# A change to a kernel

A Trainium2 kernel in raw Bass. Each change is traced through the code before it is run; then its result is given, and at the end why.

## The inputs

From the reference program:

~~~python
kernel_name = 'mk_seq_preln_d1_jaxref_r8_7ce3b1'
~~~

The reference program's inputs, by name, type and shape:

~~~text
L0_attn_x: float32 [4, 1024, 128]
L0_attn_Wqkv: float32 [128, 384]
L0_attn_Wout: float32 [128, 128]
L0_ffn_group_centroids: float32 [8, 128]
L0_ffn_expert_centroids: float32 [32, 128]
L0_ffn_bias: float32 [32]
L0_ffn_wg: float32 [32, 128, 256]
L0_ffn_wu: float32 [32, 128, 256]
L0_ffn_wd: float32 [32, 256, 128]
L0_ffn_sg: float32 [128, 256]
L0_ffn_su: float32 [128, 256]
L0_ffn_sd: float32 [256, 128]
~~~

## The kernel

This version passes the check below. Parts that the changes do not touch are left out, as marked.

~~~python
from collections import namedtuple
from contextlib import ExitStack
import concourse.bass as bass
from concourse import mybir
F32 = mybir.dt.float32
F32R = mybir.dt.float32r
BF16 = mybir.dt.bfloat16
U32 = mybir.dt.uint32
ALU = mybir.AluOpType
ACT = mybir.ActivationFunctionType
AX = mybir.AxisListType
P = 128
H, DH, WIN = 16, 8, 64
HALF = DH // 2
STRIP = 64
NS = P // STRIP
NG = H // NS
# ... lines 18 to 21 left out
PW = 2 * P
NX = 4
NU = PW // P * H // 4
NEG = -1e30
NE, NGR, TOPG, TOPK = 32, 8, 4, 4
EPG = NE // NGR
FF = 256
EPS = 1e-5
# ... lines 30 to 32 left out
def constants(N, T):
# ... lines 34 to 45 left out
    fields = {
# ... lines 47 to 54 left out
        "first": np.tile(np.arange(NE) * (cap // P), (P, 1)),
# ... lines 56 to 60 left out
    at, where = 0, {}
# ... lines 62 to 65 left out
def block_kernel(nc, x, w_qkv, w_out, group_c, expert_c, bias, w_g, w_u, w_d, s_g, s_u, s_d, const, out, where, cap):
    BT, T, D = x.shape
    N = BT * T
    NT = N // P
# ... lines 70 to 72 left out
    ROW = D + 2
    OOB = float(1 << 20)
    QK_SCALE = float(DH) ** -0.5
    CH = cap // 2
    TAB = where["cos"][0]
# ... lines 78 to 83 stand in the diff
    NFILL = 4
    assert all(n * ST >= PW * k for k, n in enumerate(FILL_ROWS[:3])) and cap <= 3 * PW
    assert D == P and cap % P == 0 and NT % 2 == 0 and H * DH == D and T % PW == 0 and T // PW == NX
    x_v = x.rearrange("b (t p) d -> p (b t) d", p=P)
    out_v = out.rearrange("b (t p) d -> p (b t) d", p=P)
    slots_d = nc.dram_tensor("expert_slots", [NSLOT, ROW], F32, kind="Internal").ap()
    pairs_d = nc.dram_tensor("pair_results", [N * TOPK, D], F32, kind="Internal").ap()
    q_d = nc.dram_tensor("rotated_queries", [NP, NPART, DH, NS, NG * PW], BF16, kind="Internal").ap()
    k_d = nc.dram_tensor("rotated_keys", [NP, NPART, DH, NS, NG * (WIN + PW)], BF16, kind="Internal").ap()
    slots_v = slots_d.rearrange("(e p j) c -> e p (j c)", p=P, j=ST)
    pairs_v = pairs_d.rearrange("(p t k) d -> t p (k d)", p=P, k=TOPK)
    with ExitStack() as ctx:
        def sb(name, shape, dt=F32, stack=None):
            return (stack or ctx).enter_context(nc.sbuf_tensor(name, shape, dt))
# ... lines 98 to 101 left out
        x_all = sb("x_all", [P, NT, D])
        xT_all = sb("xT_all", [P, WIN + N])
        xfT_all = xT_all[:, WIN:WIN + N]
        cst = sb("cst", [P, TAB])
        def field(name):
            at, n = where[name]
            return cst[:, at:at + n]
        ident = field("ident")
        numbers = field("numbers")
        pair = field("pair")
        wqkv = sb("wqkv", [P, 3 * D])
        wp = sb("wp", [P, 2, D])
        wsw = sb("wsw", [P, 2, D])
        wout = sb("wout", [P, D])
# ... lines 116 to 120 left out
        pick = sb("pick", [P, NG, P], BF16)
        mT = sb("mT", [P, PW], BF16)
        cent = sb("cent", [NGR + NE, D])
        cent_sq = sb("cent_sq", [NGR + NE, D])
# ... lines 125 to 140 stand in the diff
        rr = sb("rr", [P, 2, PW])
        r1 = sb("r1", [P, 2, PW])
        parts = sb("parts", [P, 2, 3, 2, WIN + PW], BF16)
        tabs = sb("tabs", [P, 2, T])
        mx = sb("mx", [P, 2, NS, NG])
        mp = sb("mp", [P, 2, NS, STRIP], BF16)
        pvT = sb("pvT", [P, 2, 512])
        rec = sb("rec", [P, 2, H])
        on = sb("on", [P, 2, D])
        oT = sb("oT", [P, PW])
        xfe = sb("xfe", [P, NB, 2, TOPK, ROW])
        sc = sb("sc", [P, 2, NGR + NE])
# ... lines 153 to 156 left out
        geq = sb("geq", [P, 2, NGR, TOPG])
        gsel = sb("gsel", [P, 2, NGR])
        gpen = sb("gpen", [P, 2, NGR])
# ... lines 160 to 170 left out
        sidx = sb("sidx", [P, NB, 2, TOPK], U32)
        sgw = sb("sgw", [P, FF])
        suw = sb("suw", [P, FF])
        sdw = sb("sdw", [P, 2, D])
        wgu = sb("wgu", [P, 2, 2, FF])
        wdn = sb("wdn", [P, 2, 2, D])
        fill = sb("fill", [P, ST, ROW])
        zero = sb("zero", [P, TOPK * D])
# ... lines 179 to 181 left out
        with ExitStack() as attention_only:
            qS = sb("qS", [P, NX, NG, PW], BF16, attention_only)
            kS = sb("kS", [P, NX, NG, WIN + PW], BF16, attention_only)
            pt = sb("pt", [P, NU, 512], F32, attention_only)
            vals = sb("vals", [P, 2, 2, 2, H, 32], F32, attention_only)
        wgu_parts = sb("wgu_parts", [P, 2, 2, 2, FF], F32R)
        xgT_parts = sb("xgT_parts", [P, 2, 2, cap], F32R)
        hact = sb("hact", [P, 2, 2, cap])
        sact = sb("sact", [P, 2, 2, 512])
# ... lines 191 to 201 stand in the diff
        S = namedtuple("Semaphores", names)(*[sem(n) for n in names])
        strips = [sem(f"strips{b}") for b in range(NX)]
        filled = [sem(f"filled{b}") for b in range(len(FILL_ROWS) - 1)]
        dispatched = [sem(f"dispatched{b}") for b in range(NB)]
# ... lines 206 to 210 left out
        def wait(eng, s, value):
            if not (isinstance(value, int) and value < 1):
                eng.wait_ge(s, value)
        def hold(eng):
            eng.nop(nofuse=True)
# ... lines 216 to 233 left out
                step(tile_of(m // 2, m % 2) if m < end else None,
                     tile_of((m - 1) // 2, (m - 1) % 2) if m > start else None)
        block = ctx.enter_context(nc.Block())
        @block.sync
# ... lines 238 to 247 stand in the diff
            def load_wdn(e, c):
                sp.dma_start(wdn[:, c], w_d[e].rearrange("(h p) n -> p h n", p=P)).then_inc(wdn_arrived[c], 16)
            def load_slots(e, c):
                sp.dma_start(xg[:, c].rearrange("p j c -> p (j c)"), slots_v[e]).then_inc(xg_arrived[c], 16)
            def zero_pairs():
                per = NT // NZERO
                for i in range(NZERO):
                    sp.dma_start(pairs_d.rearrange("(p t k) d -> p t (k d)", p=P, k=TOPK)[:, i * per:(i + 1) * per],
                                 zero[:, :].unsqueeze(1).broadcast_to([P, per, TOPK * D])).then_inc(S.zeroed, 16)
            def fill_slots(part, first, last):
                per = NE // NFILL
                lo, hi = FILL_ROWS[part:part + 2]
                for i in range(first, last):
                    sp.dma_start(slots_v[i * per:(i + 1) * per, lo:hi].rearrange("e p c -> p e c"),
                                 fill[lo:hi, :, :].rearrange("p j c -> p (j c)").unsqueeze(1)
                                 .broadcast_to([hi - lo, per, ST * ROW])).then_inc(filled[part], 16)
            def write_part(m, a):
                for w, (to, (first, step, count), lead) in enumerate(((q_d, Q_SLOTS[a], WIN), (k_d, K_SLOTS[a], 0))):
                    if w and a == 0:
                        sp.wait_ge(S.key_lead, m + 1)
                    rows = to[m, first:first + step * (count - 1) + 1:step].rearrange("n d s (g t) -> (d s g) n t", g=NG)
                    sp.dma_start(rows, parts[:, m % 2, a, w, lead:].unsqueeze(1)
                                 .broadcast_to([P, count, WIN + PW - lead])).then_inc(S.qk_written, 16)
            sp.wait_ge(S.fill_done, 3)
            fill_slots(0, 0, 2)
            sp.wait_ge(S.strip_fill, 2)
            for m in range(NP):
                sp.wait_ge(S.split_hi, m + 1)
                write_part(m, 0)
                sp.wait_ge(S.split_mid, m + 1)
                write_part(m, 1)
                sp.wait_ge(S.split_lo, m + 1)
                write_part(m, 2)
                wait(sp, S.p2_scores, NU * (m - NX + 1))
                sp.wait_ge(S.qk_written, 16 * 6 * (m + 1))
                for strip, given in ((qS, q_d), (kS, k_d)):
                    for s in range(NS):
                        sp.dma_start(strip[STRIP * s:STRIP * s + PEN_ROW, m % NX].rearrange("p g t -> p (g t)"),
                                     given[m, :, :, s].rearrange("r d t -> (r d) t")).then_inc(strips[m % NX], 16)
                if m < 2:
                    fill_slots(0, 2 + m, 3 + m)
                elif m < 2 * len(FILL_ROWS) - 2:
                    fill_slots(m // 2, m % 2 * 2, m % 2 * 2 + 2)
                if m == NX:
                    sp.dma_start(sgw[:, :], s_g).then_inc(S.w_loaded, 16)
                    sp.dma_start(suw[:, :], s_u).then_inc(S.w_loaded, 16)
                    sp.dma_start(sdw[:, :, :], s_d.rearrange("(c p) n -> p c n", c=2)).then_inc(S.w_loaded, 16)
# ... lines 295 to 297 left out
            sp.wait_ge(S.zero_done, 1)
            zero_pairs()
            for b in range(NB):
                sp.wait_ge(dispatched[b], 16 * 2 * TOPK * len(range(b, NP, NB)))
            for e in range(2):
                load_slots(e, e)
            def reload(e, c):
                sp.wait_ge(S.xgT_done, 2 * (e - 1))
                sp.wait_ge(S.ypair_ready, e - 1)
                load_slots(e, c)
                sp.wait_ge(S.wgu_lo, e - 1)
                load_wgu(e, c)
            def reload_down(e, c):
                sp.wait_ge(S.down_done, e - 1)
# ... lines 312 to 320 left out
            for b in range(2):
                sp.wait_ge(y_sent[b], 16 * ST * (NE // 2))
            sp.wait_ge(S.zeroed, 16 * NZERO)
            pairs_in = pairs_d.rearrange("(p t k) d -> p t (k d)", p=P, k=TOPK)
            def load_results(q):
                c = q % (NR // 2)
                sp.dma_start(results[c].rearrange("p t k d -> p (t k d)"),
# ... lines 328 to 330 left out
            for q in range(NR // 2, NT // 2):
                sp.wait_ge(S.comb_step, CSTEPS * (q - NR // 2 + 1))
                load_results(q)
        @block.gpsimd
# ... lines 335 to 347 stand in the diff
                    g.indirect_dma_start(
                        out=slots_d, out_offset=bass.IndirectOffsetOnAxis(ap=sidx[:, m % NB, j, k:k + 1], axis=0),
                        in_=xfe[:, m % NB, j, k, :], in_offset=None, bounds_check=NSLOT - 1,
                        oob_is_err=False).then_inc(dispatched[m % NB], 16)
                def paced(maxima_done):
# ... lines 353 to 373 stand in the diff
                    if z is not None:
                        pool.wait_ge(S.pos_read, z + 1)
                        hold(pool)
                    dispatch(y, 1, 1)
                    paced(4)
                    dispatch(y, 1, 2)
                    if f is not None:
# ... lines 381 to 392 stand in the diff
                    hold(pool)
# ... lines 394 to 400 stand in the diff
                        pool.wait_ge(S.xn_ready, 2 * n + 2)
                        hold(pool)
                    dispatch(z, 0, 2)
                    paced(8)
                    dispatch(z, 0, 3)
                    if p is None:
# ... lines 407 to 415 stand in the diff
                pool.wait_ge(S.yidx_ready, e + 1)
                for j in range(ST):
                    if j == 3 and more:
                        pool.wait_ge(S.h_mul, 4 * e + 8)
                    pool.wait_ge(S.y_evac, ST * e + (j + 1))
                    hold(pool)
                    g.indirect_dma_start(
                        out=pairs_d, out_offset=bass.IndirectOffsetOnAxis(ap=yidx[:, c, j:j + 1], axis=0),
                        in_=yout[:, c, j, :], in_offset=None, bounds_check=N * TOPK - 1,
# ... lines 425 to 431 left out
        def _(act):
            a = nc.scalar
            act.dma_start(wqkv[:, :], w_qkv).then_inc(S.wqkv_loaded, 16)
            act.dma_start(cent[0:NGR, :], group_c).then_inc(S.cent_loaded, 16)
            act.dma_start(cent[NGR:NGR + NE, :], expert_c).then_inc(S.cent_loaded, 16)
            act.dma_start(wout[:, :], w_out).then_inc(S.attn_w_loaded, 16)
            act.dma_start(bias_b[:, :], bias.rearrange("(o e) -> o e", o=1).broadcast_to([P, NE]))\
               .then_inc(S.attn_w_loaded, 16)
            act.wait_ge(S.cent_loaded, 32)
            a.activation(cent_sq[:, :], cent[:, :], ACT.Square, accum_out=cent_n[:, 0:1]).then_inc(S.cent_sum, 1)
            act.wait_ge(S.const_loaded, 16)
            a.copy(vals[:, :, :, :, :, :].rearrange("p x j b h c -> p (x j b h c)"),
                   field("zero").broadcast_to([P, 2 * 2 * 2 * H * 32])).then_inc(S.vals_zero, 1)
            def step(n, f, p, s, w, r, z):
                def exponentials(j, c):
                    if s is not None:
                        wait(act, S.pv_done, 2 * (s - 1) + (j + 1))
                        for st in range(NS):
                            u = 4 * j + NS * c + st
                            act.wait_ge(S.p2_scores, NU * s + (u + 1))
                            a.activation(pt[:, u], bank[2 + st][:, :], ACT.Exp, scale=QK_SCALE).then_inc(S.exp_done, 1)
                def values_out(m, j):
                    if m is not None:
                        act.wait_ge(S.pv_done, 2 * m + (j + 1))
                        wait(act, S.pvT_done, 2 * m - 1 + j)
                        a.copy(pvT[:, j], bank[6][:, :]).then_inc(S.pv_evac, 1)
                def middle():
                    if f is not None:
                        act.wait_ge(S.split_rest, f + 1)
                        a.copy(parts[:, f % 2, 1, :, WIN:], r1[:, :, :]).then_inc(S.split_mid, 1)
                values_out(w, 1)
# ... lines 463 to 469 stand in the diff
                    for j in range(2):
                        a.activation(ex4[:, j], ed4[:, j], ACT.Exp, accum_out=exs[:, j:j + 1]).then_inc(S.gate_exp, 1)
                exponentials(0, 1)
                if w is not None:
                    act.wait_ge(S.oT_done, w + 1)
                    a.copy(oT[:, :], bank[7][:, 0:PW]).then_inc(S.oT_evac, 1)
                if f is not None:
                    lead = parts[:, f % 2, :, 1, 0:WIN]
                    wait(act, S.qk_written, 16 * 6 * (f - 1))
                    if f % NX:
                        act.wait_ge(S.split_lo, f)
                        a.copy(lead, parts[:, 1 - f % 2, :, 1, PW:]).then_inc(S.key_lead, 1)
                    else:
                        a.copy(lead, field("zero").unsqueeze(2).broadcast_to([P, 3, WIN])).then_inc(S.key_lead, 1)
                    act.wait_ge(S.rope_sum, f + 1)
                    wait(act, S.qk_written, 16 * 6 * (f - 1))
                    a.copy(parts[:, f % 2, 0, :, WIN:], rr[:, :, :]).then_inc(S.split_hi, 1)
# ... lines 487 to 496 stand in the diff
                values_out(s, 0)
                if r is not None:
                    act.wait_ge(S.xfT_done, r + 1)
                    a.copy(xfT_all[:, r * PW:(r + 1) * PW], bank[5][:, 0:PW]).then_inc(S.xfT_evac, 1)
                exponentials(1, 0)
                if p is not None:
                    act.wait_ge(S.v_done, p + 1)
                    if p == 0:
                        act.wait_ge(S.vals_zero, 1)
                        act.wait_ge(S.fills, 3)
                    wait(act, S.pv_done, 2 * (p - 1))
                    new = bank[4][:, 0:PW].rearrange("p (j h d) -> p j h d", j=2, h=H)
                    b = p % 2
                    a.copy(vals[:, b, :, 1, :, 0:DH], new).then_inc(S.v_evac, 1)
                    a.copy(vals[WIN:P, b, :, 0, :, 0:DH], new[0:WIN]).then_inc(S.v_evac, 1)
                    a.copy(vals[0:WIN, b, 1, 0, :, 0:DH], new[WIN:P, 0]).then_inc(S.v_evac, 1)
                    if p:
                        act.wait_ge(S.v_evac, 3 * p)
                        a.copy(vals[0:WIN, b, 0, 0, :, 0:DH], vals[WIN:P, 1 - b, 1, 1, :, 0:DH]).then_inc(S.v_prev, 1)
                if s is not None:
                    middle()
                if f == 1:
                    a.copy(pick[:, :, :], field("head_rows").unsqueeze(2).broadcast_to([P, NG, P])).then_inc(S.pick_cast, 1)
# ... lines 520 to 532 left out
            def expert_step(en, e, ed):
# ... lines 534 to 545 left out
                if ed is not None:
# ... lines 547 to 550 left out
                    for j in range(ST):
                        a.activation(yout[:, ed.b, j], bank[6 + j // 4][:, j % 4 * D:(j % 4 + 1) * D], ACT.Copy,
                                     scale=ypair[:, ed.b, j, 1:2]).then_inc(S.y_evac, 1)
# ... lines 554 to 562 left out
        def _(pe):
# ... lines 564 to 566 left out
            def step(n, f, p, s, w, r, z):
                def first_scores(j, c):
# ... lines 569 to 583 left out
                    for i in range(4):
                        for st in range(NS):
                            rows = slice(STRIP * st, STRIP * (st + 1))
                            for hb in range(2):
                                at = j * P + hb * WIN
                                last = mm(bank[st][hb * WIN:(hb + 1) * WIN, i * P:(i + 1) * P],
# ... lines 590 to 594 left out
                def second_scores(j, c):
# ... lines 596 to 613 left out
                    for i in range(4):
                        for hb in range(2):
                            for st in range(NS):
                                rows = slice(STRIP * st, STRIP * (st + 1))
                                at = j * P + hb * WIN
                                last = mm(bank[2 + st][:, i * P + hb * WIN:i * P + (hb + 1) * WIN],
# ... lines 620 to 624 left out
                def weighted_values(m, j, c):
# ... lines 626 to 629 left out
                    for i in range(0, 4, 2):
                        for hb in range(2):
                            for ii in (i, i + 1):
                                for st in range(NS):
# ... lines 634 to 636 left out
                                    last = mm(bank[6][32 * (h % 4):32 * (h % 4 + 1), to:to + WIN],
# ... lines 638 to 641 left out
                def norm_turned():
# ... lines 643 to 646 left out
                    for j in range(2):
                        last = nc.tensor.transpose(bank[5][:, j * P:(j + 1) * P], xn[:, j], ident)
                    last.then_inc(S.xnT_done, 1)
                def projection_swapped():
# ... lines 651 to 653 left out
                    for c in range(2):
                        last = mm(bank[5][:, c * PW:(c + 1) * PW], wsw[:, c], xT_all[:, WIN + f * PW:WIN + (f + 1) * PW],
                                  start=True, stop=True)
                    last.then_inc(S.proj_done, 1)
                def projection():
# ... lines 659 to 663 left out
                    for c in range(2):
                        last = mm(bank[4][:, c * PW:(c + 1) * PW], wp[:, c], xT_all[:, WIN + f * PW:WIN + (f + 1) * PW],
# ... lines 666 to 683 left out
                if w is not None:
# ... lines 685 to 687 left out
                    for j in range(2):
                        for q in range(4):
                            last = nc.tensor.transpose(bank[6 + j][:, q * P:(q + 1) * P], pvT[:, j, q * P:(q + 1) * P],
# ... lines 691 to 711 left out
                if w is not None:
                    pe.wait_ge(S.onorm, w + 1)
                    for j in range(2):
                        last = nc.tensor.transpose(bank[7][:, j * P:(j + 1) * P], on[:, j], ident)
# ... lines 716 to 723 left out
                if w is not None:
                    pe.wait_ge(S.oT_evac, w + 1)
                    for j in range(2):
                        last = mm(bank[7][:, PW + j * D:PW + (j + 1) * D], oT[:, j * P:(j + 1) * P], wout[:, :],
                                  start=True, stop=True)
                    last.then_inc(S.wout_done, 1)
                if r is not None:
# ... lines 731 to 735 left out
                    for j in range(2):
                        last = nc.tensor.transpose(bank[5][:, j * P:(j + 1) * P], xfe[:, r % NB, j, 0, 0:D], ident)
# ... lines 738 to 740 left out
                if p is not None:
# ... lines 742 to 746 left out
                    for j in range(2):
                        at = WIN + p * PW + j * P
                        last = mm(bank[4][:, j * D:(j + 1) * D], xT_all[:, at:at + P], wqkv[:, 2 * D:3 * D],
# ... lines 750 to 753 left out
                if r is not None:
                    pe.wait_ge(S.xfT_evac, r + 1)
                    for j in range(2):
                        at = PW + j * (NGR + NE)
                        last = mm(bank[5][:, at:at + NGR + NE], xfT_all[:, r * PW + j * P:r * PW + (j + 1) * P],
# ... lines 759 to 763 left out
                if p is not None:
# ... lines 765 to 767 left out
                    for j in range(2):
                        last = nc.tensor.transpose(bank[7][:, :].bitcast(BF16)[:, j * P:(j + 1) * P],
# ... lines 770 to 779 left out
            def shared_step(m, md):
# ... lines 781 to 789 left out
                if md is not None:
                    pe.wait_ge(S.sh_mul, 2 * md.n + 2)
                    wait(pe, S.sh_added, md.n - 1)
                    for j in range(4):
                        for h in range(2):
                            last = mm(bank[4 + md.b][:, j * D:(j + 1) * D], sact[:, md.b, h, j * P:(j + 1) * P],
# ... lines 796 to 799 left out
            def expert_step(en, e, ed):
                def gate_up(ch):
                    for h in range(2):
                        for w in range(2):
                            wait(pe, (S.h_act, S.h_mul)[w],
                                 4 * e.n + (2 * ch + h - 1) if not isinstance(e.n, int) or e.n else 2 * ch + h - 1)
                            for wp, xp in ((0, 0), (0, 1), (1, 0)):
                                last = mm(bank[2 + 2 * w + h][:, 0:CH],
# ... lines 808 to 824 left out
                if ed is not None:
# ... lines 826 to 828 left out
                    for j in range(ST):
                        for h in range(2):
                            last = mm(bank[6 + j // 4][:, j % 4 * D:(j % 4 + 1) * D],
                                      hact[:, ed.b, h, j * P:(j + 1) * P], wdn[:, ed.b, h, :],
                                      start=(h == 0), stop=(h == 1))
                    last.then_inc(S.down_done, 1)
# ... lines 835 to 837 left out
            pe.wait_ge(S.h_act, 4 * NE)
            pe.wait_ge(S.h_mul, 4 * NE)
            shared_steps(shared_step, SHARED_EARLY, N // 512)
        @block.vector
# ... lines 842 to 871 stand in the diff
                                    AX.X, ALU.max).then_inc(S.p1_reduced, NS)
                top = mx[:, :, :, :].rearrange("p j s g -> p (j s) g")
                minus_part = lambda part: mp[:, :, :, part * NG:(part + 1) * NG].rearrange("p j s g -> p (j s) g")
                def minus():
                    dve.wait_ge(S.p1_reduced, NU * (p + 1))
                    wait(dve, S.mT_done, p)
                    if p == 0:
                        dve.wait_ge(S.fills, 3)
                    v.tensor_scalar(minus_part(0), top, -1.0, None, ALU.mult).then_inc(S.negm, 1)
                    dve.wait_ge(S.negm, 2 * p + 1)
                    v.scalar_tensor_tensor(minus_part(1), top, -1.0, minus_part(0), ALU.mult,
                                           ALU.subtract).then_inc(S.negm, 1)
# ... lines 884 to 898 stand in the diff
                    v.tensor_tensor(r1[:, :, :], rr[:, :, :], parts[:, f % 2, 0, :, WIN:], ALU.subtract).then_inc(S.split_rest, 1)
                def low():
                    dve.wait_ge(S.split_mid, f + 1)
                    wait(dve, S.qk_written, 16 * 6 * (f - 1))
                    v.tensor_tensor(parts[:, f % 2, 2, :, WIN:], r1[:, :, :], parts[:, f % 2, 1, :, WIN:], ALU.subtract).then_inc(S.split_lo, 1)
                def normalise():
                    sums = bank_pairs[3][:, :, :].rearrange("p j (h d) -> p j h d", h=H)
                    dve.wait_ge(S.pvT_done, 2 * w + 2)
                    v.reciprocal(rec[:, :, :], sums[:, :, :, DH]).then_inc(S.recip, 1)
                    wait(dve, S.oT_done, w)
                    dve.wait_ge(S.recip, w + 1)
                    v.tensor_tensor(on[:, :, :].rearrange("p j (h d) -> p j h d", h=H), sums[:, :, :, 0:DH],
                                    rec[:, :, :].unsqueeze(3).broadcast_to([P, 2, H, DH]), ALU.mult).then_inc(S.onorm, 1)
                def add_attention():
                    dve.wait_ge(S.wout_done, w + 1)
                    xs = x_all[:, 2 * w:2 * w + 2, :]
                    v.tensor_tensor(xs, xs, bank[7][:, PW:2 * PW].rearrange("p (j d) -> p j d", j=2), ALU.add)\
                     .then_inc(S.x1_ready, 1)
                def second_stats():
                    dve.wait_ge(S.x1_ready, w + 1)
                    for j in range(2):
# ... lines 920 to 949 stand in the diff
                        dve.wait_ge(S.attn_w_loaded, 16 * 2)
                    v.tensor_tensor(es[:, :, :], sc[:, :, NGR:NGR + NE],
                                    bias_b[:, :].unsqueeze(1).broadcast_to([P, 2, NE]), ALU.add).then_inc(S.route, 1)
                def groups():
                    for j in range(2):
                        hold(dve)
                        v.max(gm8[:, j], sc[:, j, 0:NGR]).then_inc(S.route, 1)
                    for j in range(2):
                        dve.wait_ge(S.route, 16 * r + 2 + j)
                        hold(dve)
                        v.max_index(gi8[:, j], gm8[:, j], sc[:, j, 0:NGR]).then_inc(S.route, 1)
                    dve.wait_ge(S.route, 16 * r + 5)
                    v.tensor_tensor(geq[:, :, :, :],
                                    numbers[:, 0:NGR].unsqueeze(1).unsqueeze(3).broadcast_to([P, 2, NGR, TOPG]),
                                    gi8[:, :, 0:TOPG].unsqueeze(2).broadcast_to([P, 2, NGR, TOPG]), ALU.is_equal)\
                     .then_inc(S.route, 1)
                    dve.wait_ge(S.route, 16 * r + 6)
                    v.tensor_reduce(gsel[:, :, :], geq[:, :, :, :], AX.X, ALU.add).then_inc(S.route, 1)
                def masked():
                    dve.wait_ge(S.route, 16 * r + 7)
                    v.tensor_scalar(gpen[:, :, :], gsel[:, :, :], 1e9, -1e9, ALU.mult, ALU.add).then_inc(S.route, 1)
# ... lines 971 to 1006 left out
                def places():
# ... lines 1008 to 1012 left out
                    v.scalar_tensor_tensor(place[:, :, :], over[:, :, :], OOB, both, ALU.mult, ALU.add)\
                     .then_inc(S.pos_read, 1)
                def chosen():
                    dve.wait_ge(S.pos_read, z + 1)
                    v.tensor_tensor(ohp[:, :, :, :], oh[:, :, :, :],
                                    place[:, :, :].unsqueeze(2).broadcast_to([P, 2, TOPK, NE]), ALU.mult).then_inc(S.slots, 1)
                    dve.wait_ge(S.slots, 2 * z + 2)
                    wait(dve, dispatched[z % NB], 16 * 2 * TOPK * (z // NB))
                    with nc.allow_low_precision("one whole number and zeros"):
                        v.tensor_reduce(sidx[:, z % NB], ohp[:, :, :, :], AX.X, ALU.add).then_inc(S.slot_ready, 1)
                def gates():
                    dve.wait_ge(S.gate_exp, 2 * z + 2)
                    v.reciprocal(exr[:, :], exs[:, :]).then_inc(S.gate_done, 1)
                    dve.wait_ge(S.gate_done, 2 * z + 1)
                    v.tensor_tensor(xfe[:, z % NB, :, :, D + 1], ex4[:, :, :],
                                    exr[:, :].unsqueeze(2).broadcast_to([P, 2, TOPK]), ALU.mult).then_inc(S.gate_done, 1)
                def at(m, operation, *args):
# ... lines 1030 to 1039 stand in the diff
                at(z, places)
                at(z, chosen)
                at(w, normalise)
                at(p, maxima, 0, 1)
# ... lines 1044 to 1058 stand in the diff
                at(r, scores)
                at(r, groups)
                if s is not None:
                    at(f, low)
                at(r, masked)
# ... lines 1064 to 1083 stand in the diff
                                 v.tensor_copy(eye2_b[:, :], field("eye2")),
                                 v.tensor_copy(marks[:, 0, 0], field("first"))):
                        copy.then_inc(S.casts, 1)
                    dve.wait_ge(S.cent_len, 3)
# ... lines 1088 to 1093 stand in the diff
                    for h in range(2):
                        dve.wait_ge(S.sh_act, 2 * m.n + (h + 1))
                        dve.wait_ge(S.sh_gu, 4 * m.n + (2 * h + 2))
                        v.tensor_tensor(sact[:, m.b, h], sact[:, m.b, h], bank[2 + h][:, :], ALU.mult)\
                         .then_inc(S.sh_mul, 1)
                if md is not None:
                    dve.wait_ge(S.sh_down, md.n + 1)
                    xs = x_all[:, bass.ds(4 * md.n, 4), :]
                    v.tensor_tensor(xs, xs, bank[4 + md.b][:, :].rearrange("p (t d) -> p t d", d=D), ALU.add)\
                     .then_inc(S.sh_added, 1)
            shared_steps(shared_step, 0, SHARED_EARLY)
            def combine(q):
# ... lines 1106 to 1108 left out
                v.tensor_tensor(two[:, :, 0:2], two[:, :, 0:2], two[:, :, 2:TOPK], ALU.add).then_inc(S.half_sum, 1)
                xp = x_all[:, 2 * q:2 * q + 2, :]
                for k in range(2):
# ... lines 1112 to 1114 left out
                    v.tensor_tensor(xp, xp, two[:, :, k], ALU.add).then_inc(S.comb_step, 1)
# ... lines 1116 to 1183 left out
~~~

## The check

Each version is built for the chip and then run in the instruction-level simulator with its race detector on. The run must end, and the outputs must be finite and agree with the reference within bounds. A version can fail by a data race, a semaphore race, a deadlock, NaN or inf, wrong values, a read of memory that it has not written, or a refusal by the build. The simulator fills memory that was never written with NaN and refuses most reads of bytes that still belong to an earlier tile. The race detector takes semaphore waits and drains, with what follows from them, as order. Queue order serves between TensorE's matmuls and transposes, except in the row-tile case below; on another engine it does not order a compute instruction's write after an earlier compute instruction's read, whatever the distance. It also counts as data races, when nothing orders them, two engines on one PSUM bank and 32-partition quadrant, reads included; two matmuls from different row tiles of one tiling mode into one bank and quadrant; and two Pool instructions in which different Q7 cores both read or both write the same 16 partitions, the cores being counted from each operand's start partition. A wait on an engine's compute instruction covers its earlier compute instructions. Most reads of SBUF or PSUM bytes last written under another tensor's name are refused, padding included.

## Change 1, to the kernel above

~~~diff
--- before.py
+++ after.py
@@ -78,6 +78,9 @@
     SHARED_EARLY = 2
     NR = 16
     CSTEPS = 2
+    GROUPS = ((0, 2), (2, 4), (4, 12), (12, 20), (20, 28), (28, 32))
+    def group_of(n):
+        return [g for g, (first, last) in enumerate(GROUPS) if first <= 2 * n < last][0]
     NB = 3
     NZERO = 8
     FILL_ROWS = (0, 52, 103, P)
@@ -125,16 +128,19 @@
         cent_n = sb("cent_n", [NGR + NE, 4])
         centT = sb("centT", [P, NGR + NE])
         bias_b = sb("bias_b", [P, NE])
-        mhalf = sb("mhalf", [P, 4])
-        st1 = sb("st1", [P, 2, 6])
+        mhalf = sb("mhalf", [P, 8])
+        powers = sb("powers", [P, 3, 2])
+        st1 = sb("st1", [P, NT, 6])
         st2 = sb("st2", [P, 2, 6])
-        mv1 = sb("mv1", [P, 2, 2, 2])
+        mv1 = sb("mv1", [P, NT, 2])
         mv2 = sb("mv2", [P, 2, 2, 2])
-        ve1 = sb("ve1", [P, 2])
-        pn = sb("pn", [P, 2, 2])
-        pin = sb("pin", [P, 2, 2])
-        pout = sb("pout", [P, 2, 2, 2])
-        ve = sb("ve", [P, 2, 2])
+        ve1 = sb("ve1", [P, NT])
+        pn = sb("pn", [P, NT])
+        off1 = sb("off1", [P, NT])
+        pin = sb("pin", [P, 3, 2])
+        pout = sb("pout", [P, 2, 3, 2])
+        off2 = sb("off2", [P, 2])
+        unit = sb("unit", [P, 2])
         xn = sb("xn", [P, 2, D])
         ta = sb("ta", [P, 2, PW])
         tb = sb("tb", [P, 2, PW])
@@ -191,11 +197,11 @@
         yout = sb("yout", [P, 2, ST, D])
         rload = sb("rload", [P, NR, TOPK, D])
         results = [rload[:, 2 * c:2 * c + 2] for c in range(NR // 2)]
-        names = """const_loaded tab_loaded x_first x_loaded wqkv_loaded attn_w_loaded w_loaded cent_loaded fill_done zero_done
+        names = """const_loaded tab_loaded x_first x_next x_loaded wqkv_loaded attn_w_loaded w_loaded cent_loaded fill_done zero_done
         zeroed cent_sum cent_len cent_unit centT_done centT_evac casts pick_cast fills swapped strip_fill strip_pen key_lead
-        ln1 n_pow xn_ready xnT_done xnT_evac proj_done rope_c rope_s rope_sum split_hi split_rest split_mid split_lo
+        st1_done mv1_done ve1_ready n_pow off1_ready xn_ready xnT_done xnT_evac proj_done rope_c rope_s rope_sum split_hi split_rest split_mid split_lo
         qk_written v_done v_evac v_prev vals_zero p1_scores p1_reduced negm mT_done mT_evac
-        p2_scores exp_done pv_done pv_evac pvT_done recip onorm oT_done oT_evac wout_done x1_ready ln2 w_pow xf_ready xf_copied
+        p2_scores exp_done pv_done pv_evac pvT_done recip onorm oT_done oT_evac wout_done x1_ready ln2 powers_set w_pow off2_ready unit_ready xf_ready xf_copied
         xfT_done xfT_evac router_done sc_ready route gate_exp gate_done sel_ready acc_ready pos_done
         pos_read slots slot_ready sh_gu sh_act sh_mul sh_down sh_added
         xgT_done xgT_hi xgT_lo wgu_hi wgu_lo gu_done h_act h_mul down_done y_evac ypair_ready yidx_ready half_sum comb_step stored""".split()
@@ -238,10 +244,11 @@
         def _(sp):
             sp.dma_start(x_all[:, 0:4, :], x_v[:, 0:4, :]).then_inc(S.x_first, 16)
             sp.dma_start(cst[:, :], const[:, 0:TAB]).then_inc(S.const_loaded, 16)
+            sp.dma_start(x_all[:, 4:12, :], x_v[:, 4:12, :]).then_inc(S.x_next, 16)
             sp.dma_start(tabs[:, :, :], const[:, TAB:TAB + 2 * T].rearrange("p (w t) -> p w t", w=2))\
               .then_inc(S.tab_loaded, 16)
             sp.wait_ge(S.wqkv_loaded, 16)
-            sp.dma_start(x_all[:, 4:NT, :], x_v[:, 4:NT, :]).then_inc(S.x_loaded, 16)
+            sp.dma_start(x_all[:, 12:NT, :], x_v[:, 12:NT, :]).then_inc(S.x_loaded, 16)
             def load_wgu(e, c):
                 sp.dma_start(wgu[:, c, 0], w_g[e]).then_inc(wgu_arrived[c], 16)
                 sp.dma_start(wgu[:, c, 1], w_u[e]).then_inc(wgu_arrived[c], 16)
@@ -335,13 +342,30 @@
         def _(pool):
             g = nc.gpsimd
             g.memset(mhalf[:, :], -0.5).then_inc(S.cent_len, 1)
+            g.memset(powers[:, 0], -0.5).then_inc(S.powers_set, 1)
+            g.memset(powers[:, 1], 0.5).then_inc(S.powers_set, 1)
+            g.memset(powers[:, 2], -0.5).then_inc(S.powers_set, 1)
             g.memset(fill[:, :, 0:D], 0.0).then_inc(S.fill_done, 1)
             g.memset(fill[:, :, D:D + 1], OOB).then_inc(S.fill_done, 1)
             g.memset(fill[:, :, D + 1:ROW], 0.0).then_inc(S.fill_done, 1)
             g.memset(qS[:, :, :, :].rearrange("p x g t -> p (x g t)").bitcast(F32), 1.0019378662109375).then_inc(S.strip_fill, 1)
+            def first_power(group):
+                first, last = GROUPS[group]
+                pool.wait_ge(S.ve1_ready, group + 1)
+                pool.wait_ge(S.cent_len, 1)
+                g.tensor_tensor(pn[:, first:last], ve1[:, first:last], mhalf[:, 0:last - first], ALU.pow).then_inc(S.n_pow, 1)
+            first_power(0)
+            first_power(1)
+            pool.wait_ge(S.cent_sum, 1)
+            g.tensor_scalar(cent_n[:, 1:2], cent_n[:, 0:1], 1e-24, None, ALU.max).then_inc(S.cent_len, 1)
+            pool.wait_ge(S.cent_len, 2)
+            g.tensor_tensor(cent_n[:, 2:3], cent_n[:, 1:2], mhalf[0:NGR + NE, 0:1], ALU.pow).then_inc(S.cent_len, 1)
+            g.memset(kS[:, :, :, :].rearrange("p x g t -> p (x g t)").bitcast(F32), 0.0).then_inc(S.strip_fill, 1)
             g.memset(zero[:, :], 0.0).then_inc(S.zero_done, 1)
             g.memset(xT_all[:, 0:WIN], 0.0).then_inc(S.fills, 1)
             g.memset(mp[:, :, :, :], 0.0).then_inc(S.fills, 1)
+            pool.wait_ge(S.vals_zero, 1)
+            g.memset(vals[:, :, :, :, :, DH:DH + 1], 1.0).then_inc(S.fills, 1)
             def step(n, f, p, s, w, r, z):
                 y = z - 1 if z is not None and 0 < z and z - 1 + 4 < NP else None
                 def dispatch(m, j, k):
@@ -353,21 +377,10 @@
                     if p is not None:
                         pool.wait_ge(S.p1_reduced, NU * p + maxima_done)
                         hold(pool)
-                def first_power():
-                    pool.wait_ge(S.ln1, 5 * n + 5)
-                    if n == 0:
-                        pool.wait_ge(S.cent_len, 1)
-                    g.tensor_tensor(pn[:, n % 2], ve1[:, :], mhalf[:, 0:2], ALU.pow).then_inc(S.n_pow, 1)
-                if n is not None and s is None:
-                    first_power()
-                if n == 0:
-                    pool.wait_ge(S.cent_sum, 1)
-                    g.tensor_scalar(cent_n[:, 1:2], cent_n[:, 0:1], 1e-24, None, ALU.max).then_inc(S.cent_len, 1)
-                    pool.wait_ge(S.cent_len, 2)
-                    g.tensor_tensor(cent_n[:, 2:3], cent_n[:, 1:2], mhalf[0:NGR + NE, 0:1], ALU.pow)\
-                     .then_inc(S.cent_len, 1)
-                    pool.wait_ge(S.vals_zero, 1)
-                    g.memset(vals[:, :, :, :, :, DH:DH + 1], 1.0).then_inc(S.fills, 1)
+                if f is not None and f < 3:
+                    first_power(f + 2)
+                if f == 2:
+                    first_power(5)
                 if y is not None:
                     paced(2)
                     dispatch(y, 1, 0)
@@ -381,12 +394,10 @@
                         pool.wait_ge(S.rope_sum, f + 1)
                         hold(pool)
                     dispatch(y, 1, 3)
-                if n is not None and s is not None:
-                    first_power()
                 if z is not None:
                     if z < len(FILL_ROWS) - 1:
                         pool.wait_ge(filled[z], 16 * NFILL)
-                    pool.wait_ge(S.xf_copied, 3 * z + 3)
+                    pool.wait_ge(S.xf_copied, z + 1)
                     pool.wait_ge(S.xf_ready, 2 * z + 2)
                     pool.wait_ge(S.gate_done, 2 * z + 2)
                     pool.wait_ge(S.slot_ready, z + 1)
@@ -394,7 +405,7 @@
                     paced(6)
                     dispatch(z, 0, 0)
                     if w is not None:
-                        pool.wait_ge(S.ln2, 8 * w + 4)
+                        pool.wait_ge(S.ln2, 6 * w + 4)
                         hold(pool)
                     dispatch(z, 0, 1)
                     if n is not None:
@@ -407,9 +418,12 @@
                         for k in range(TOPK):
                             dispatch(z, 1, k)
                 if w is not None:
-                    pool.wait_ge(S.ln2, 8 * w + 8)
-                    g.tensor_tensor(pout[:, w % 2], pin[:, :, :], mhalf[:, :].rearrange("p (a j) -> p a j", a=2), ALU.pow)\
-                     .then_inc(S.w_pow, 1)
+                    pool.wait_ge(S.ln2, 6 * w + 6)
+                    if w == 0:
+                        pool.wait_ge(S.powers_set, 3)
+                    wait(pool, S.xf_ready, 2 * (w - 1))
+                    wait(pool, S.unit_ready, w - 1)
+                    g.tensor_tensor(pout[:, w % 2], pin[:, :, :], powers[:, :, :], ALU.pow).then_inc(S.w_pow, 1)
             attention_steps(step)
             pool.wait_ge(S.zeroed, 16 * NZERO)
             def scatter(e, c, more):
@@ -463,7 +477,20 @@
                 if f is not None:
                     act.wait_ge(S.xnT_done, f + 1)
                     a.copy(xT_all[:, WIN + f * PW:WIN + (f + 1) * PW], bank[5][:, 0:PW]).then_inc(S.xnT_evac, 1)
+                if n is not None:
+                    act.wait_ge(S.off1_ready, group_of(n) + 1)
+                    wait(act, S.xnT_done, n)
+                    for t in (2 * n, 2 * n + 1):
+                        a.activation(xn[:, t % 2], x_all[:, t, :], ACT.Identity, bias=off1[:, t:t + 1], scale=pn[:, t:t + 1])\
+                         .then_inc(S.xn_ready, 1)
                 exponentials(0, 0)
+                if r is not None:
+                    act.wait_ge(S.off2_ready, r + 1)
+                    wait(act, dispatched[r % NB], 16 * 2 * TOPK * (r // NB))
+                    for j in range(2):
+                        a.activation(xfe[:, r % NB, j, :, 0:D], x_all[:, 2 * r + j:2 * r + j + 1, :].broadcast_to([P, TOPK, D]),
+                                     ACT.Identity, bias=off2[:, j:j + 1], scale=pout[:, r % 2, 0, j:j + 1])\
+                         .then_inc(S.xf_ready, 1)
                 if z is not None:
                     act.wait_ge(S.route, 16 * z + 15)
                     wait(act, S.gate_done, 2 * z)
@@ -487,10 +514,6 @@
                 if s is None:
                     middle()
                 if r is not None:
-                    act.wait_ge(S.xf_ready, 2 * r + 2)
-                    for j in range(2):
-                        a.copy(xfe[:, r % NB, j, 1:TOPK, 0:D],
-                               xfe[:, r % NB, j, 0:1, 0:D].broadcast_to([P, TOPK - 1, D])).then_inc(S.xf_copied, 1)
                     a.copy(xfe[:, r % NB, :, :, D:D + 1],
                            pair[:, 2 * TOPK * r:2 * TOPK * (r + 1)].rearrange("p (j k o) -> p j k o", j=2, o=1))\
                      .then_inc(S.xf_copied, 1)
@@ -842,30 +865,41 @@
         def _(dve):
             v = nc.vector
             v.memset(ones_b[:, :], 1.0).then_inc(S.casts, 1)
-            v.memset(kS[:, :, :, :].rearrange("p x g t -> p (x g t)").bitcast(F32), 0.0).then_inc(S.strip_fill, 1)
+            dve.wait_ge(S.wqkv_loaded, 16)
+            for w in range(2):
+                given = wqkv[:, w * D:(w + 1) * D].rearrange("p (g s c i) -> p c i s g", s=NS, c=2, i=HALF)
+                into = wsw[:, w].rearrange("p (c i s g) -> p c i s g", c=2, i=HALF, s=NS)
+                for c in range(2):
+                    v.tensor_copy(into[:, c], given[:, 1 - c]).then_inc(S.swapped, 1)
+                v.tensor_copy(wp[:, w].rearrange("p (d s g) -> p d s g", s=NS, g=NG),
+                              wqkv[:, w * D:(w + 1) * D].rearrange("p (g s d) -> p d s g", s=NS, d=DH))\
+                 .then_inc(S.swapped, 1)
+            def statistics(first, last):
+                for t in range(first, last):
+                    v.bn_stats(st1[:, t], x_all[:, t, :]).then_inc(S.st1_done, 1)
+                for t in range(first, last):
+                    dve.wait_ge(S.st1_done, t + 1)
+                    hold(dve)
+                    v.bn_aggr(mv1[:, t], st1[:, t]).then_inc(S.mv1_done, 1)
+            def variances(group):
+                first, last = GROUPS[group]
+                dve.wait_ge(S.mv1_done, last)
+                v.tensor_scalar(ve1[:, first:last], mv1[:, first:last, 1], EPS, None, ALU.add).then_inc(S.ve1_ready, 1)
+            def offsets(group):
+                first, last = GROUPS[group]
+                dve.wait_ge(S.n_pow, group + 1)
+                v.scalar_tensor_tensor(off1[:, first:last], mv1[:, first:last, 0], -1.0, pn[:, first:last], ALU.mult, ALU.mult)\
+                 .then_inc(S.off1_ready, 1)
             dve.wait_ge(S.x_first, 16)
+            for g in range(2):
+                statistics(*GROUPS[g])
+                variances(g)
+            for g in range(2):
+                offsets(g)
             def step(n, f, p, s, w, r, z):
                 row = lambda t: x_all[:, t, :]
                 by_group = lambda ap: ap.rearrange("p j (g e) -> p j g e", g=NGR)
                 by_head = lambda bk: bk[:, :].rearrange("p (h d) -> p h d", h=H)
-                def first_stats():
-                    if n == 2:
-                        dve.wait_ge(S.x_loaded, 16)
-                    for j in range(2):
-                        v.bn_stats(st1[:, j], row(2 * n + j)).then_inc(S.ln1, 1)
-                    for j in range(2):
-                        dve.wait_ge(S.ln1, 5 * n + 1 + j)
-                        hold(dve)
-                        v.bn_aggr(mv1[:, n % 2, j], st1[:, j]).then_inc(S.ln1, 1)
-                    dve.wait_ge(S.ln1, 5 * n + 4)
-                    wait(dve, S.n_pow, n)
-                    v.tensor_scalar(ve1[:, :], mv1[:, n % 2, :, 1], EPS, None, ALU.add).then_inc(S.ln1, 1)
-                def first_norm():
-                    dve.wait_ge(S.n_pow, n + 1)
-                    wait(dve, S.xnT_done, n)
-                    for j in range(2):
-                        v.tensor_scalar(xn[:, j], row(2 * n + j), mv1[:, n % 2, j, 0:1], pn[:, n % 2, j:j + 1],
-                                        ALU.subtract, ALU.mult).then_inc(S.xn_ready, 1)
                 def maxima(j, c):
                     dve.wait_ge(S.p1_scores, NU * p + 4 * j + NS * (c + 1))
                     v.tensor_reduce(mx[:, j, :, 4 * c:4 * c + 4], bank_pairs[0][:, :, :].rearrange("p s (c j) -> p s c j", c=4),
@@ -884,15 +918,30 @@
                 def rotate():
                     at = f % NX * PW
                     if f == 0:
+                        dve.wait_ge(S.x_next, 16)
+                    if f == 1:
+                        dve.wait_ge(S.x_loaded, 16)
+                    group = GROUPS[f + 2] if f < 3 else None
+                    if group:
+                        statistics(group[0], group[0] + 5)
+                    if f == 0:
                         dve.wait_ge(S.tab_loaded, 16)
                     for q, (t, bk, done) in ((1, (tb, bank[5], S.rope_s)), (0, (ta, bank[4], S.rope_c))):
                         dve.wait_ge(S.proj_done, 2 * f + 2 - q)
                         v.tensor_tensor(t[:, :, :], bk[:, :].rearrange("p (c t) -> p c t", c=2),
                                         tabs[:, q:q + 1, at:at + PW].broadcast_to([P, 2, PW]), ALU.mult).then_inc(done, 1)
+                        if group and q:
+                            statistics(group[0] + 5, group[0] + 7)
                     dve.wait_ge(S.rope_c, f + 1)
                     dve.wait_ge(S.rope_s, f + 1)
                     wait(dve, S.split_hi, f)
                     v.tensor_tensor(rr[:, :, :], ta[:, :, :], tb[:, :, :], ALU.add).then_inc(S.rope_sum, 1)
+                    if group:
+                        statistics(group[0] + 7, group[1])
+                        variances(f + 2)
+                    if f == 2:
+                        statistics(*GROUPS[5])
+                        variances(5)
                 def rest():
                     dve.wait_ge(S.split_hi, f + 1)
                     wait(dve, S.split_mid, f)
@@ -920,30 +969,26 @@
                         hold(dve)
                         v.bn_stats(st2[:, j], row(2 * w + j)).then_inc(S.ln2, 1)
                     for j in range(2):
-                        dve.wait_ge(S.ln2, 8 * w + 1 + j)
+                        dve.wait_ge(S.ln2, 6 * w + 1 + j)
                         hold(dve)
                         v.bn_aggr(mv2[:, w % 2, j], st2[:, j]).then_inc(S.ln2, 1)
                 def lengths():
                     var = mv2[:, w % 2, :, 1]
-                    dve.wait_ge(S.ln2, 8 * w + 4)
+                    dve.wait_ge(S.ln2, 6 * w + 4)
                     wait(dve, S.w_pow, w)
-                    v.tensor_scalar(pin[:, 0], var, EPS, None, ALU.add).then_inc(S.ln2, 1)
-                    dve.wait_ge(S.ln2, 8 * w + 5)
-                    v.reciprocal(ve[:, 0], pin[:, 0]).then_inc(S.ln2, 1)
-                    dve.wait_ge(S.ln2, 8 * w + 6)
-                    v.scalar_tensor_tensor(ve[:, 1], ve[:, 0], float(D), var, ALU.mult, ALU.mult).then_inc(S.ln2, 1)
-                    dve.wait_ge(S.ln2, 8 * w + 7)
-                    v.tensor_scalar(pin[:, 1], ve[:, 1], 1e-24, None, ALU.max).then_inc(S.ln2, 1)
+                    v.tensor_scalar(pin[:, 0:2], var.unsqueeze(1).broadcast_to([P, 2, 2]), EPS, None, ALU.add).then_inc(S.ln2, 1)
+                    v.tensor_scalar(pin[:, 2], var, float(D), 1e-24 * EPS, ALU.mult, ALU.max).then_inc(S.ln2, 1)
                 def second_norm():
                     dve.wait_ge(S.w_pow, r + 1)
-                    wait(dve, dispatched[r % NB], 16 * 2 * TOPK * (r // NB))
-                    for j in range(2):
-                        v.tensor_scalar(xfe[:, r % NB, j, 0, 0:D], row(2 * r + j), mv2[:, r % 2, j, 0:1],
-                                        pout[:, r % 2, 0, j:j + 1], ALU.subtract, ALU.mult).then_inc(S.xf_ready, 1)
+                    wait(dve, S.xf_ready, 2 * r)
+                    v.scalar_tensor_tensor(off2[:, :], mv2[:, r % 2, :, 0], -1.0, pout[:, r % 2, 0], ALU.mult, ALU.mult)\
+                     .then_inc(S.off2_ready, 1)
+                    v.tensor_tensor(unit[:, :], pout[:, r % 2, 1], pout[:, r % 2, 2], ALU.mult).then_inc(S.unit_ready, 1)
                 def scores():
                     dve.wait_ge(S.router_done, r + 1)
+                    dve.wait_ge(S.unit_ready, r + 1)
                     v.tensor_tensor(sc[:, :, :], bank[5][:, PW:PW + 2 * (NGR + NE)].rearrange("p (j e) -> p j e", j=2),
-                                    pout[:, r % 2, 1].unsqueeze(2).broadcast_to([P, 2, NGR + NE]), ALU.mult)\
+                                    unit[:, :].unsqueeze(2).broadcast_to([P, 2, NGR + NE]), ALU.mult)\
                      .then_inc(S.sc_ready, 1)
                     dve.wait_ge(S.sc_ready, r + 1)
                     if r == 0:
@@ -1030,10 +1075,12 @@
                     if m is not None:
                         operation(*args)
                 if s is None:
-                    at(n, first_stats)
                     at(f, rotate)
                     at(f, rest)
-                    at(n, first_norm)
+                    if f is not None:
+                        offsets(f + 2)
+                    if f == 2:
+                        offsets(5)
                     at(f, low)
                 at(p, maxima, 0, 0)
                 at(r, second_norm)
@@ -1044,15 +1091,11 @@
                 if s is not None:
                     at(f, rotate)
                 at(z, gates)
-                if s is not None:
-                    at(n, first_stats)
                 at(p, maxima, 1, 0)
                 if s is not None:
                     at(f, rest)
                 at(w, add_attention)
                 at(w, second_stats)
-                if s is not None:
-                    at(n, first_norm)
                 at(p, maxima, 1, 1)
                 at(p, minus)
                 at(w, lengths)
@@ -1064,20 +1107,8 @@
                 at(r, experts)
                 at(r, mark)
                 at(r, totals)
-                if n == 0:
-                    dve.wait_ge(S.wqkv_loaded, 16)
-                    for w in range(2):
-                        given = wqkv[:, w * D:(w + 1) * D].rearrange("p (g s c i) -> p c i s g", s=NS, c=2, i=HALF)
-                        into = wsw[:, w].rearrange("p (c i s g) -> p c i s g", c=2, i=HALF, s=NS)
-                        for c in range(2):
-                            v.tensor_copy(into[:, c], given[:, 1 - c]).then_inc(S.swapped, 1)
-                        v.tensor_copy(wp[:, w].rearrange("p (d s g) -> p d s g", s=NS, g=NG),
-                                      wqkv[:, w * D:(w + 1) * D].rearrange("p (g s d) -> p d s g", s=NS, d=DH))\
-                         .then_inc(S.swapped, 1)
+                if f == 0:
                     dve.wait_ge(S.const_loaded, 16)
-                    dve.wait_ge(S.strip_fill, 1)
-                    v.tensor_copy(kS[:, 0, :, 0:WIN], field("pen").unsqueeze(2).broadcast_to([P, NG, WIN])).then_inc(S.strip_pen, 1)
-                if f == 0:
                     for copy in (v.tensor_copy(ident_b[:, :], ident),
                                  v.tensor_copy(before_b[:, :], field("before")),
                                  v.tensor_copy(maskq_b[:, :], field("maskq")),
@@ -1088,6 +1119,8 @@
                     v.tensor_scalar(cent_sq[:, :], cent[:, :], cent_n[:, 2:3], None, ALU.mult).then_inc(S.cent_unit, 1)
                     dve.wait_ge(S.centT_done, 1)
                     v.tensor_copy(centT[:, :], bank[0][:, 0:NGR + NE]).then_inc(S.centT_evac, 1)
+                    dve.wait_ge(S.strip_fill, 2)
+                    v.tensor_copy(kS[:, 0, :, 0:WIN], field("pen").unsqueeze(2).broadcast_to([P, NG, WIN])).then_inc(S.strip_pen, 1)
             attention_steps(step)
             def shared_step(m, md):
                 if m is not None:
~~~

### Trace

1. The hunks, in order.
 - GROUPS and `group_of`: 32 tiles in six groups.
 - Buffers: `mhalf` [P,8]; new `powers`, `off1`, `off2`, `unit`; `st1`, `mv1`, `ve1`, `pn` per tile; `pin`, `pout` of three rows; `ve` gone.
 - Semaphores: `ln1` out; `x_next`, `st1_done`, `mv1_done`, `ve1_ready`, `off1_ready`, `powers_set`, `off2_ready`, `unit_ready` in.
 - SP: x arrives in tiles 0:4, 4:12, 12:NT.
 - Pool: `first_power` per group, centroid work before the loop, and the `kS` memset moved here from DVE; `ln2` counts 8 to 6 per pair; `xf_copied` 3 to 1.
 - ACT: writes `xn` and all four copies in `xfe` by Identity with scale and bias.
 - DVE: `swapped` copies and first statistics before the loop, later statistics inside `rotate`, `lengths` and `second_norm` rewritten, and the `kS` pen copy moved from `n == 0` to the end of `f == 0`.

2. Lags. `y` requires `z - 1 + 4 < NP`, so p = z + 4, with s, w, r one apart between. `xn` has one buffer, and ACT copies for f (`xnT_done, f + 1`) before writing for n (`xnT_done, n`), so n = f + 1. The ring `wait(sp, S.p2_scores, NU * (m - NX + 1))` with NX = 4 suggests p = f - 2 and s = f - 3; the body of `attention_steps` is left out. For f = 0, s is None under any such lag.

3. Does a group's offset arrive in time? n = 0 and 1 use groups 0 and 1, computed before the loop. n = 2 needs `off1_ready` 3, from `offsets(2)` at f = 0, one step earlier. n = 6 needs 4, from f = 1; n = 10 needs 5 and n = 14 needs 6, both from f = 2. With s = f - 3, f = 2 is still in the `s is None` branch. Pool raises `n_pow` 1, 2 before the loop, 3 at f = 0, 4 at f = 1, 5 and 6 at f = 2, each after `ve1_ready`. The counts meet.

4. Is x present before its statistics? Tiles 4 to 11 follow `x_next, 16` at f = 0; tiles 12 on follow `x_loaded, 16` at f = 1. ACT reads x only after `off1_ready`, which DVE raises past those waits. `x_loaded` is issued after `wqkv_loaded`, as DVE's own prologue wait also needs. `mhalf[:, 0:last - first]` reaches 8 columns, which the new size holds.

5. The pool prologue: `cent_len` goes 1 (memset), 2 (max), 3 (pow), with waits between. `vals_zero` and `cent_sum` come from ACT lines that do not wait on Pool. DVE's prologue waits on `n_pow` 1 and 2, and Pool's first two powers wait only on `ve1_ready` and `cent_len`. No cycle appears.

6. Second norm: `lengths` gives two `ln2` increments after four, so 6w + 6 is right. Pool rewrites `pout[:, w % 2]` after `xf_ready` 2(w-1) and `unit_ready` w-1, covering its readers at pair w-2. `off2` is rewritten after `xf_ready, 2 * r`. Is `unit` rewritten while the previous `scores` reads it? `dve.wait_ge(S.sc_ready, r + 1)` directly behind that read orders it. The new `unit` value is (v+EPS)^0.5 · (D·v)^-0.5, which is the old reciprocal length times the standard deviation; r·std/(√D·√v) matches the old `(D·v/(v+EPS))^-0.5`.

7. `xfe`: ACT waits `dispatched[r % NB]` before writing, and `xf_copied` now has one increment per r, awaited as z + 1. PE's transposing wait is left out. The scale and bias operands are [P,1] FP32 in SBUF, legal for ScalarE as the Trainium skill states in its account of the affine step.

8. The `kS` memset: Pool raises `strip_fill` to 1 for `qS`, then 2 for `kS`. SP waits 2 before its loop and DVE waits 2 before the pen copy. So the memset is ordered before both.

9. The pen copy: `v.tensor_copy(kS[:, 0, :, 0:WIN], field("pen")...)` writes all 128 partitions of slot 0, columns 0 to 63 of each group. SP's load for m = 0 writes `strip[STRIP * s:STRIP * s + PEN_ROW, m % NX]`, with all of g and t, so it covers those columns in rows 0 to PEN_ROW-1 of each strip. The bytes overlap. What orders the two?
 - Before the change, the copy stood at the end of step `n == 0`, so it came ahead of every f = 0 instruction on DVE. SP's `sp.wait_ge(S.split_lo, 1)` is raised by DVE's later `low`, and a wait on an engine's compute instruction covers its earlier compute instructions. That closed it.
 - After the change, f = 0 runs `at(f, low)` in the `s is None` branch. The `if f == 0:` block comes only at the end of the same step. There DVE does the casts, waits `cent_len, 3` and `centT_done, 1`, copies `centT`, waits `strip_fill, 2`, and only then writes the pen.
 - SP for m = 0 waits on `wqkv_loaded`, `fill_done`, `strip_fill` 2, `split_hi` 1, `key_lead` 1, `split_mid` 1, `split_lo` 1 and `qk_written` 96. The `p2_scores` value is negative and skipped. All of these can be met before the pen copy is issued. No printed SP line waits on `strip_pen`.

10. Could the other direction be ordered, the pen copy behind the DMA? Its printed waits are `const_loaded`, `cent_len`, `centT_done` and `strip_fill`; none is `strips[0]`. PE's lines around `centT_done` are left out, but had they waited for the strips, the pen would overwrite the loaded key leads for good. As printed, nothing orders the two writes. Where the two write different values, whichever lands last also decides the lead keys of rows below PEN_ROW, though the race itself comes first.

11. Remaining places: `swapped` copies now precede `wsw` readers even earlier. The `st1` growth and its neighbours are a few KiB at most. The semaphore total rises by seven.

12. Ranking: the counts, groups and second norm close. The moved pen copy does not: DVE's write of `kS[:, 0, :, 0:WIN]` and SP's first strip load touch the same bytes, and the move took away the `split_lo` order. This holds on every schedule, since no chain joins them. The forecast is a data race at m = 0.

Verdict before the run: it fails with a data race (chance of passing: 7 in 100).

### Result

The version failed with a data race.

~~~text
RaceCondition: Single-core race (core 0)
WRITE(kS) without proper synchronization with prior op WRITE(kS) which is DVE instruction #50, but this WRITE is only synchronized with DVE instructions through #42. The current op is SDMA packets on HWDGE queue of SP (qSPDynamicHW) engines 0,1,2,3,4,5,6,7,8,9,10,11,12,13,14,15 (#14 on engine 0).
Prior Instruction I-8323 : DVE TensorCopy wait:S[strip_fill]>=2 out=[dt.bfloat16@kS_set:[[10240, 128], [320, 8], [1, 64]]] in=[dt.float32@cst_set+521:[[746, 128], [0, 8], [0, 64]]]  update:S[strip_pen]++1
Current Instruction I-75 :  SP DMACopy out=[dt.bfloat16@kS_set:[[10240, 48], [1, 2560]]] in=[dt.bfloat16@rotated_keys_set:[[5120, 48], [1, 2560]]] queue=qSPDynamicHW mode=Copy oob_is_err=True cce_op=AluOpType.bypass single_packet=False ant_dge_precooked=True  update:S[strips0]+=16
~~~

## Trying a fix

Step 9 found this fault. DVE #50 is the pen copy. Five casts, `cent_sq`, `centT` and the copy make eight instructions behind `low`, likely #42, which SP's `split_lo` wait covers. The SP #14 write of `kS` needs `strip_pen` before m = 0's loads.

~~~diff
--- before.py
+++ after.py
@@ -286,4 +286,6 @@
                 sp.wait_ge(S.split_lo, m + 1)
                 write_part(m, 2)
+                if m == 0:
+                    sp.wait_ge(S.strip_pen, 1)
                 wait(sp, S.p2_scores, NU * (m - NX + 1))
                 sp.wait_ge(S.qk_written, 16 * 6 * (m + 1))
~~~

`strip_pen` rises once, with the pen copy, so every strip load follows that write and the loaded key leads stay. The new risk is a cycle: the copy waits for `const_loaded`, `cent_len`, `centT_done` and `strip_fill`, none of which visibly needs the strips, and at f = 0 there is no p or s. PE's lines around `centT_done` are left out. No count or space changes. A second fault hidden behind this race is the larger doubt. Chance of passing: 86 in 100.

The patched version passed the check.

The run confirms that the wait removes the race and makes no cycle; the patched version was not run on a chip. It cures the fault by waiting on the pen copy's own increment. It gives up the overlap of m = 0's loads with DVE's casts and `centT` copy, `qS` included, though the pen copy touches only `kS`. Another place is DVE: the pen copy, with its waits, ahead of `at(f, low)` at f = 0. That placing was not run.

## Why change 1 failed

The rule comes from the check: a wait on an engine's compute instruction covers its earlier compute instructions, not its later ones. Before the change the pen copy preceded `low`, so SP's wait on `split_lo` covered it; no wait on `strip_pen` was needed on SP.

On a chip nothing printed orders the two writes either. Harm is unclear: for f = 0 the key lead written is `field("zero")`, and the values of `pen` in the loaded rows are left out; where they are zero too, the bytes would be equal. Not run.

The trace in hindsight. The forecast was right, and step 9 decided it: it named both writes, the earlier protection by `split_lo` and the waits of SP that no longer help.

Step 6 misnames one value. The new `unit` is not the old reciprocal length times the standard deviation but, floors aside, the old reciprocal length `(D·v/(v+EPS))^-0.5` itself, so its conclusion that the two match stands. The counts recheck: `n_pow` up to 6, `ln2` at 6w + 6, seven semaphores more.

Steps 2 and 3 rest on the left-out body of `attention_steps`. Step 10's remark that the last writer decides the lead keys rests on the left-out `pen` field, which the result leaves open. The patched version shows that the other changed places hold together under the check; none was tested alone.

To carry over. When a one-time write by an engine is moved later in its queue, find which later increment of that engine used to carry its order to a DMA over the same bytes, and check that the increment still comes after the write.
